# A change to a kernel

A Trainium2 kernel in raw Bass. Each change is traced through the code before it is run; then its result is given, and at the end why.

## The inputs

From the reference program:

~~~python
kernel_name = 'mk_adaln_attn_ffn_d1_seqx_r4_553b1d'
~~~

The reference program's inputs, by name, type and shape:

~~~text
x: float32 [8, 512, 256]
cond_1024: float32 [8, 256]
L0_cond_Wx: float32 [256, 256]
L0_cond_Wh: float32 [256, 256]
L0_cond_b: float32 [256]
L0_attn_A_log: float32 [64]
L0_attn_D: float32 [256]
L0_attn_C_re: float32 [256, 64]
L0_attn_C_im: float32 [256, 64]
L0_attn_log_dt: float32 [256]
L0_cond2_W_f: float32 [256, 256]
L0_cond2_b_f: float32 [256]
L0_cond2_W_i: float32 [256, 256]
L0_cond2_b_i: float32 [256]
L0_cond2_W_h: float32 [256, 256]
L0_cond2_b_h: float32 [256]
L0_ffn_router_w: float32 [256, 16]
L0_ffn_router_b: float32 [16]
L0_ffn_w_gate: float32 [16, 256, 352]
L0_ffn_w_up: float32 [16, 256, 352]
L0_ffn_w_down: float32 [16, 352, 256]
L0_ffn_sw_gate: float32 [256, 352]
L0_ffn_sw_up: float32 [256, 352]
L0_ffn_sw_down: float32 [352, 256]
~~~

## The kernel

This version passes the check below. Parts that the changes do not touch are left out, as marked.

~~~python
from contextlib import ExitStack
import concourse.bass as bass
from concourse import mybir
F32 = mybir.dt.float32
I32 = mybir.dt.int32
BF16 = mybir.dt.bfloat16
F32R = mybir.dt.float32r
ACT = mybir.ActivationFunctionType
ALU = mybir.AluOpType
AX = mybir.AxisListType
P = 128
B, S, D = 8, 512, 256
C = D // P
TB = S // P
R = B * TB
Q = 32
J = P // Q
W = D // J
G = 8
NST = 64
NH = NST // Q
NG = D // J
CG = 4
NCH = NG // CG
NSLOT = 6
IT = S // G // 2
KG = NG // IT
F = 352
FT = [(0, 128), (128, 128), (256, 96)]
NE, K = 16, 2
CAP = int(-(-1.25 * B * S * K // NE))
CT = CAP // P
HALF = CAP // 2
DX = D + 2
XG = 2 * CT * DX
XGP = -(-XG // 8) * 8
EW = 2 * C * F + 3 * D
N = B * S
PIECES = NE
EPS = 1e-8
WARM = 8
GR = 2 * TB
NGR = R // GR
TURNS = [[(0, t, 6, t) for t in range(4)], [(1, t, 7, t) for t in range(4)], [(c, 4, 6, c) for c in range(2)]]
EARLY = 4
AHEAD = EARLY - 1
def build(nc, x_tok, x_steps, h0_rec, h0_gate, wx_d, wh_d, b_rec_d, a_bc_d, a_q_d, dt_bc_d, dt_q_d, c_q_d, d_k_d,
          gate_w, gate_b, router_w, router_b, sh_gate, sh_up, sh_down, ex_gate, ex_up, ex_down,
          ident_d, consts_d, iota_t_d, tri_d, resets_d, iota_e_d, rows_to_d, out):
    k_pad = nc.dram_tensor("k_pad", [D, 2 * P], F32).ap()
    slots_in = nc.dram_tensor("slots_in", [NE * CAP, DX], F32).ap()
    with ExitStack() as ctx:
        def sb(name, shape, dt=F32):
            return ctx.enter_context(nc.sbuf_tensor(name, shape, dt))
        def sem(name):
            return ctx.enter_context(nc.semaphore(name))
        xtok = sb("xtok", [P, R, D])
        brow = sb("brow", [1, D])
        h0r = sb("h0r", [P, C, B])
        h0g = sb("h0g", [P, C, B])
        a_bc = sb("a_bc", [P, NST])
        a_q = sb("a_q", [P, NH])
        dt_bc = sb("dt_bc", [P, NG, J])
        dt_q = sb("dt_q", [P, NG + KG])
        c_q = sb("c_q", [P, NG, NH])
        d_k = sb("d_k", [P, IT])
        dta_q = sb("dta_q", [P, NG + KG, NH])
        lam = sb("lam", [P, NG, NH])
        gb = sb("gb", [P, 3, C])
        rw = sb("rw", [P, C, Q])
        rb = sb("rb", [P, NE])
        ident = sb("ident", [P, P])
# ... lines 73 to 86 left out
        wx = shared.enter_context(nc.sbuf_tensor("wx", [P, C, D], F32))
        wh = shared.enter_context(nc.sbuf_tensor("wh", [P, C, D], F32))
        gw = shared.enter_context(nc.sbuf_tensor("gw", [P, 3, C, D], F32))
        big = shared.enter_context(nc.sbuf_tensor("big", [P, R * D], F32))
        uT = big[:, :].rearrange("p (k t b) -> p k t b", k=C, b=B)
        hidT = big[:, :].rearrange("p (c r t) -> p c r t", c=C, t=P)
        tok = shared.enter_context(nc.sbuf_tensor("tok", [P, R * DX], F32))
        u_tok = tok[:, 0:R * D].rearrange("p (g j r) -> p g j r", j=J, r=R)
        hid_tok = tok[:, :].rearrange("p (r d) -> p r d", d=DX)
        hring = tok[:, 7168:7168 + 2 * G * C * Q].rearrange("p (n k q) -> p n k q", n=2 * G, k=C)
        mid = shared.enter_context(nc.sbuf_tensor("mid", [P, R * D], F32))
        x1T = mid[:, :].rearrange("p (c r t) -> p c r t", c=C, t=P)
        blank = mid[:, 0:CT * DX].rearrange("p (t d) -> p t d", t=CT)
        arena = shared.enter_context(nc.sbuf_tensor("arena", [P, 11776], F32))
        def part(at, shape):
            n = 1
            for s in shape:
                n *= s
            v = arena[:, at:at + n]
            if len(shape) == 2:
                return v.rearrange("p (a b) -> p a b", a=shape[0])
            if len(shape) == 3:
                return v.rearrange("p (a b c) -> p a b c", a=shape[0], b=shape[1])
            if len(shape) == 4:
                return v.rearrange("p (a b c d) -> p a b c d", a=shape[0], b=shape[1], c=shape[2])
            return v
# ... lines 113 to 131 left out
        def in_mid(at):
            return mid[:, at:at + 512]
# ... lines 134 to 136 left out
        up_raw = [[in_mid(4096), in_mid(4608), in_mid(5120)], [in_mid(5632), in_mid(6144), in_mid(6656)],
                  [in_mid(7168), in_mid(7680), wh[:].rearrange("p c d -> p (c d)")]]
        sact3 = [mid[:, at:at + 1536].rearrange("p (f t) -> p f t", f=3) for at in (0, 1536, 3072, 5632)]
        xg = mid[:, 0:XG].rearrange("p (z t d) -> p z t d", z=2, t=CT)
# ... lines 141 to 147 left out
        def place(name, shape, dt=F32R):
            return taken.enter_context(nc.sbuf_tensor(name, shape, dt))
        OLD = 5 * C * D
        place("in_front", [P, OLD + R * D + R * DX], F32)
        ring = place("ring", [P, NSLOT * CG * J * P], F32)
        taken.close()
        taken = ExitStack()
        tiles = [ring[:, n * CG * J * P:(n + 1) * CG * J * P].rearrange("p (g j t) -> p g j t", g=CG, j=J) for n in range(NSLOT)]
        pairs = [ring[:, n * CG * J * P:(n + 2) * CG * J * P].rearrange("p (z g n) -> p z g n", z=2, g=CG) for n in range(0, NSLOT, 2)]
        sw_lo = place("sw_lo", [P, EW])
        place("weights_rest", [P, OLD - EW + R * D + R * DX + 2584], F32)
# ... lines 159 to 187 left out
        GU = 2 * C * F
        def one_back(i, z):
            return i - 1 + z, 1 - z
        def one_on(i, z):
            return i + z, 1 - z
# ... lines 193 to 196 left out
        ps = ctx.enter_context(nc.psum_tensor("ps", [P, 8, 512], F32))
        names = """s_first s_const s_x s_ps0 s_zero s_dtm s_dta s_lam s_kq s_kqe s_kc s_kmm s_kev s_sum s_zt s_h s_xdone s_hist
            s_utr s_uev s_uea s_ust s_pa s_pe s_qe s_tmm s_st s_xc s_qmm s_y s_ytr s_x1 s_c s_out
            s_x1tr s_x1ev s_fmm s_cmm s_fi s_sa s_ic s_ln s_dif s_ex s_hid s_htr s_hev s_hadd s_lg s_z s_e s_cnt s_rank s_idx s_wt
            s_sw s_swhi s_swlo s_gu s_shhi s_shlo s_sahi s_salo s_smm s_ssil s_sact s_sdn s_sacc s_sc s_zf
            s_blank s_rows s_dest s_xtr s_xhi s_xev s_whg s_wlg s_whd s_wld s_emm s_esil s_eact s_ehi s_elo s_edn s_eev""".split()
        sems = {n: sem(n) for n in names}
        (s_first, s_const, s_x, s_ps0, s_zero, s_dtm, s_dta, s_lam, s_kq, s_kqe, s_kc, s_kmm, s_kev, s_sum, s_zt, s_h, s_xdone, s_hist,
         s_utr, s_uev, s_uea, s_ust, s_pa, s_pe, s_qe, s_tmm, s_st, s_xc, s_qmm, s_y, s_ytr, s_x1, s_c, s_out,
         s_x1tr, s_x1ev, s_fmm, s_cmm, s_fi, s_sa, s_ic, s_ln, s_dif, s_ex, s_hid, s_htr, s_hev, s_hadd, s_lg, s_z, s_e, s_cnt, s_rank, s_idx, s_wt,
# ... lines 207 to 211 left out
        s_late = sem("s_late")
        s_tile = [sem("s_tile%d" % n) for n in range(NSLOT)]
        s_yst = [sem("s_yst0"), sem("s_yst1")]
        s_ewg = [sem("s_ewg0"), sem("s_ewg1")]
# ... lines 216 to 218 left out
        first = ((wx, wx_d), (tri, tri_d), (brow, b_rec_d))
        state = ((wh, wh_d), (h0r, h0_rec))
        loads = ((a_q, a_q_d), (dt_q, dt_q_d), (a_bc, a_bc_d),
                 (dt_bc, dt_bc_d), (c_q, c_q_d), (d_k, d_k_d), (consts, consts_d), (iota_t, iota_t_d), (rows_to, rows_to_d))
        late = ((ident, ident_d), (h0g, h0_gate), (gw, gate_w), (gb, gate_b), (rw, router_w), (rb, router_b),
                (resets, resets_d), (iota_e, iota_e_d))
        FIRST_LOADED, STATE_LOADED, LOADED, LATE = 16 * len(first), 16 * len(state), 16 * len(loads), 16 * len(late)
        NT = 2 * C
        def gate_bank(t, q):
            return (2 * t) % 6 + q if q < 2 else 2 + t
        def shared_banks(nf):
            if nf < 3 * AHEAD:
                return ((0, 1), (4, 5), (4, 5))[nf % 3]
            return nf % 2, 2 + nf % 2
        def sums_at(group, t):
            return ps[:, 2 * group + t % 2, t // 2 * W:(t // 2 + 1) * W]
        def u_out(engine, copy, half, done):
            for n in range(half, 2 * C * TB, 2):
                tb, k, bq = n // (2 * C), n // 2 % C, n % 2
                engine.wait_ge(s_utr, n + 1)
                for j in range(J):
                    last = copy(u_tok[:, Q * k:Q * k + Q, j, :].rearrange("p g (b t) -> p g b t", t=TB)[:, :, 4 * bq:4 * bq + 4, tb],
                                ps[:, 2 + n % 4, :].rearrange("p (b j g) -> p j g b", b=4, j=J)[:, j])
                last.then_inc(done, 1)
        @block.sync
        def _(sp):
# ... lines 245 to 248 left out
                sp.dma_start(dst[:], src).then_inc(s_state, 16)
            sp.dma_start(xst[:, 1], x_steps[1]).then_inc(s_xs[1], 16)
            for dst, src in loads:
                sp.dma_start(dst[:], src).then_inc(s_const, 16)
            sp.wait_ge(s_zero, 1)
            sp.dma_start(k_pad[:, 0:P].rearrange("(c p) t -> p c t", p=P), zero[:, 0:C * P].rearrange("p (c t) -> p c t", c=C)).then_inc(s_kst, 16)
            sp.wait_ge(s_kst, 16)
            kv = k_pad[:, P:2 * P].rearrange("(c q j) t -> j c q t", c=J, j=KG)
            def ahead(i, z):
                sp.wait_ge(s_xdone, 2 * i + z + 1)
                sp.dma_start(xst[:, z], x_steps[bass.ds(2 * i + 2 + z, 1)].rearrange("o p k t b -> (o p) k t b")).then_inc(s_xs[z], 16)
            def kernel_home(i):
                sp.wait_ge(s_kev, i + 1)
                for j in range(KG):
                    sp.dma_start(kv[j, :, bass.ds(i, 1)].rearrange("c q t -> (c q) t"), ksb[Q * j:Q * j + J]).then_inc(s_kst, 16)
            sp.wait_ge(s_blank, 1)
            with sp.Fori(0, PIECES) as i:
                ahead(i, 0)
                sp.dma_start(xtok[:, bass.ds(i * (R // PIECES), R // PIECES)], x_tok[:, bass.ds(i * (R // PIECES), R // PIECES)]).then_inc(s_x, 16)
                ahead(i, 1)
                sp.dma_start(slots_in[bass.ds(i * CAP, CAP)].rearrange("(p t) d -> p (t d)", p=P), blank.rearrange("p t d -> p (t d)")).then_inc(s_zf, 16)
                kernel_home(i)
            ahead(PIECES, 0)
            for dst, src in late:
                sp.dma_start(dst[:], src).then_inc(s_late, 16)
            ahead(PIECES, 1)
            kernel_home(PIECES)
            kt = bass.AP(k_pad.tensor, 1, [[1, P], [2 * P * NG, J], [2 * P, NG], [1, P]])
            def toeplitz(s):
                for g in range(CG):
                    sp.dma_start(tiles[s % NSLOT][:, g], kt[:, :, CG * s + g, :]).then_inc(s_tile[s % NSLOT], 16)
            sp.wait_ge(s_kst, 16 + 16 * KG * PIECES + 16 * KG)
            for n, pair in enumerate(pairs):
                at = PIECES + 1 + CG * n
                with sp.Fori(at, at + CG) as i:
                    for z in range(2):
                        ahead(i, z)
                        sp.dma_start(pair[:, z, bass.ds(i - at, 1)].rearrange("p o (j t) -> p (o j) t", j=J),
                                     kt[:, :, bass.ds(i + ((2 * n + z) * CG - at), 1), :].rearrange("p j o t -> p j (o t)")).then_inc(s_tile[2 * n + z], 16)
                    kernel_home(i)
            with sp.Fori(PIECES + 1 + 3 * CG, IT) as i:
                for z in range(2):
                    ahead(i, z)
                kernel_home(i)
            sp.wait_ge(s_kst, 16 + 16 * KG * IT)
            for s in range(NSLOT, NCH):
                sp.wait_ge(s_tmm, s - NSLOT + 1)
                toeplitz(s)
            sp.wait_ge(s_x1, NCH + 2)
            sp.dma_start(swg, sh_gate).then_inc(s_sw, 16)
            sp.dma_start(swu, sh_up).then_inc(s_sw, 16)
            sp.dma_start(swd, sh_down).then_inc(s_sw, 16)
            def gate_up_weights(z, e):
                sp.dma_start(gate_of(ew[:, z]), ex_gate[bass.ds(e, 1)].rearrange("o p c f -> (o p) c f")).then_inc(s_ewg[z], 16)
                sp.dma_start(up_of(ew[:, z]), ex_up[bass.ds(e, 1)].rearrange("o p c f -> (o p) c f")).then_inc(s_ewg[z], 16)
            def down_weights(z, e):
                sp.dma_start(down_of(ew[:, z]), ex_down[bass.ds(e, 1)].rearrange("o p c f -> (o p) c f")).then_inc(s_ewd[z], 16)
            def inputs(z, e):
                sp.dma_start(xg[:, z], slots_in[bass.ds(e * CAP, CAP)].rearrange("(t p) d -> p t d", p=P)).then_inc(s_xg[z], 16)
            sp.wait_ge(s_wt, NGR)
            for z in range(2):
                gate_up_weights(z, z)
                down_weights(z, z)
            def first_sum(b):
                sp.wait_ge(s_sacc, b + 1)
                sp.wait_ge(s_hadd, b + 1)
                sp.dma_start(home[:, TB * b:TB * b + TB], xtok[:, TB * b:TB * b + TB]).then_inc(s_out, 16)
# ... lines 316 to 336 left out
        def _(pool):
            pool.memset(zero[:], 0.0).then_inc(s_zero, 1)
            pool.memset(blank, 0.0).then_inc(s_rows, 1)
            def kernel_args(i):
                d = dta_q[:, bass.ds(KG * i, KG), :].rearrange("p g h -> p (g h)")
                pool.tensor_tensor(kqx, d.unsqueeze(2).to_broadcast([P, KG * NH, P]), iota_t[:].unsqueeze(1).to_broadcast([P, KG * NH, P]), ALU.mult).then_inc(s_kq, 1)
            def power_args(s):
                pool.tensor_tensor(pw[:, s % 2], dt_bc[:, CG * s:CG * s + CG, :].rearrange("p g j -> p (g j)").unsqueeze(2).to_broadcast([P, CG * J, NST]),
                                   a_bc[:].unsqueeze(1).to_broadcast([P, CG * J, NST]), ALU.mult).then_inc(s_pa, 1)
# ... lines 346 to 353 left out
            zeros = zero[:, 0:C * G * B].rearrange("p (k t b) -> p k t b", k=C, b=B)
            def keep(i, half):
                group = hring[:, G * half:G * half + G, :, 0:B][:, ::-1].rearrange("p t k b -> p k t b")
                pool.wait_ge(s_zero, 1)
                pool.wait_ge(s_h, 4 * G * i + 2 * G * half + 2 * G + 2)
                pool.tensor_tensor(uT[:, :, bass.ds(i * (-2 * G) + (S - G - G * half), G), :], group, zeros, ALU.add).then_inc(s_hist, 1)
            with pool.Fori(0, IT) as i:
                keep(i, 0)
# ... lines 362 to 370 left out
            for g in range(NGR):
# ... lines 372 to 375 left out
                for k in range(K):
# ... lines 377 to 380 left out
                    for r in range(GR * g, GR * (g + 1)):
                        pool.indirect_dma_start(out=slots_in[:, :], out_offset=bass.IndirectOffsetOnAxis(ap=idx[:, k, r:r + 1], axis=0),
                                                in_=hid_tok[:, r, :], in_offset=None, bounds_check=NE * CAP - 1, oob_is_err=False).then_inc(s_sc, 16)
            def rows_of(i, z):
                pool.wait_ge(s_xg[z], 16 * i + 16)
                if i > 0:
                    pool.wait_ge(s_yst[z], 16 * CT * i)
                pool.wait_ge(s_zero, 1)
                pool.tensor_copy(share[:, z], xg[:, z, :, D + 1])
                pool.tensor_copy(dest[:, z], xg[:, z, :, D]).then_inc(s_dest, 1)
            def results_home(i, z):
                pool.wait_ge(s_dest, 2 * i + z + 1)
                if i + z > 0:
                    pool.wait_ge(s_yst[1 - z], 16 * CT * (i + z))
                for t in range(CT):
                    pool.wait_ge(s_eev, 10 * i + 5 * z + t + 1)
                    pool.wait_ge(s_zero, 1)
                    pool.indirect_dma_start(out=out[:, :], out_offset=bass.IndirectOffsetOnAxis(ap=dest[:, z, t:t + 1], axis=0),
                                            in_=yo[:, z, t], in_offset=None, bounds_check=N + CAP - 1, oob_is_err=True, compute_op=ALU.add).then_inc(s_yst[z], 16)
            pool.wait_ge(s_smm, 3 * B)
            pool.wait_ge(s_out, 16 * B)
# ... lines 402 to 405 left out
            results_home(NE // 2 - 1, 1)
        @block.tensor
        def _(pe):
            pe.wait_ge(s_zero, 1)
            zero16 = zero[:].bitcast(BF16)
            def keep_up(columns):
                nc.tensor.matmul(ps[:, 6, 0:columns], zero16[:, 0:P], zero16[:, 0:columns], start=True, stop=True)
            def kernel_sums(piece):
                half, h = piece // NH, piece % NH
                at = slice(half * P // 2, (half + 1) * P // 2)
                for j in range(KG):
                    last = nc.tensor.matmul(ps[Q * j:Q * j + J, 4, at], cblk[:, j, h], kqx[:, NH * j + h, at], start=piece == 0, stop=h == NH - 1,
                                            skip_group_check=True, tile_position=(0, Q * j))
                if piece == 2 * NH - 1:
                    last.then_inc(s_kmm, 1)
            def xpart(bank, t):
                for k in range(C):
                    for j in range(J):
                        nc.tensor.matmul(sums_at(bank, t)[Q * j:Q * j + B], xst[:, bank, k, t], wx[:, k, j * W:(j + 1) * W],
                                         start=t < 2 and k == 0, stop=False, skip_group_check=True, tile_position=(0, Q * j))
                for j in range(J):
                    last = nc.tensor.matmul(sums_at(bank, t)[Q * j:Q * j + B], tri[0:1, 1, 0:B], brow[:, j * W:(j + 1) * W],
                                            start=False, stop=False, skip_group_check=True, tile_position=(0, Q * j))
                return last
            for _ in range(WARM):
                keep_up(512)
            pe.wait_ge(s_ps0, 1)
            pe.wait_ge(s_first, FIRST_LOADED)
            pe.wait_ge(s_xs[0], 16)
            for t in range(G):
                last = xpart(0, t)
            last.then_inc(s_xdone, 1)
            def steps(i, bank):
                for t in range(G):
                    n = bank * G + t
                    for k in range(C):
                        pe.wait_ge(s_h, 4 * G * i + 2 * n + k + 1)
                        for j in range(J):
                            last = nc.tensor.matmul(sums_at(bank, t)[Q * j:Q * j + B], hring[:, (n - 1) % (2 * G), k, 0:B], wh[:, k, j * W:(j + 1) * W],
                                                    start=False, stop=True, skip_group_check=True, tile_position=(0, Q * j))
                    last.then_inc(s_sum, 1)
                    if t == 0:
                        pe.wait_ge(s_xs[1 - bank], 16 * i + 16 + 16 * bank)
                    last = xpart(1 - bank, t)
                    if t == G - 1:
                        last.then_inc(s_xdone, 1)
                    if 11 <= n < 11 + 2 * NH:
                        if n == 11:
                            pe.wait_ge(s_ps0, 1)
                            pe.wait_ge(s_kqe, i + 1)
                            pe.wait_ge(s_kc, i + 1)
                        kernel_sums(n - 11)
            pe.wait_ge(s_state, STATE_LOADED)
            with pe.Fori(0, IT) as i:
                for bank in range(2):
                    steps(i, bank)
            pe.wait_ge(s_hist, 2 * IT + 2)
            pe.wait_ge(s_kev, IT)
            pe.wait_ge(s_late, LATE)
            n = 0
            for tb in range(TB):
                for k in range(C):
                    for bq in range(2):
                        if n >= 4:
                            pe.wait_ge((s_uev, s_uea)[n % 2], (n - 4) // 2 + 1)
                        for b in range(4):
                            last = nc.tensor.transpose(ps[:, 2 + n % 4, b * P:(b + 1) * P], uT[:, k, S - (tb + 1) * P:S - tb * P, 4 * bq + b], ident[:])
                        last.then_inc(s_utr, 1)
                        n += 1
            def own_block(s, slot, use, first):
                z = slot % 2
                pe.wait_ge(s_ust, s + 1)
                pe.wait_ge(s_pe, s + 1)
                pe.wait_ge(s_tile[slot], 16 * CG * use + 16 * CG)
                for g in range(CG):
                    if not first and g % 2 == 0:
                        pe.wait_ge(s_y, 2 * s - 3 + g // 2)
                    o = (g % 2) * (P + NST)
                    for j in range(J):
                        nc.tensor.matmul(ps[Q * j:Q * j + Q, 2 * z + g // 2, o:o + P], ust[:, z, g, j], tiles[slot][:, g, j],
                                         start=g % 2 == 0, stop=False, skip_group_check=True, tile_position=(0, Q * j))
                    for j in range(J):
                        last = nc.tensor.matmul(ps[Q * j:Q * j + Q, 2 * z + g // 2, o + P:o + P + NST], ust[:, z, g, j], pw[:, z, J * g + j],
                                                start=False, stop=False, skip_group_check=True, tile_position=(0, Q * j))
                last.then_inc(s_tmm, 1)
            def carried(s, z):
                pe.wait_ge(s_ps0, 1)
                pe.wait_ge(s_xc, s + 1)
                pe.wait_ge(s_qe, s + 1)
                for g in range(CG):
                    o = (g % 2) * (P + NST)
                    for h in range(NH):
                        for j in range(J):
                            last = nc.tensor.matmul(ps[Q * j:Q * j + Q, 2 * z + g // 2, o:o + P], xc[Q * j:Q * j + Q, z, NH * g + h], qx[Q * j:Q * j + Q, z, NH * g + h],
                                                    start=False, stop=True, skip_group_check=True, tile_position=(Q * j, Q * j))
                    if g % 2 == 1:
                        last.then_inc(s_qmm, 1)
            def by_time(s, z):
                pe.wait_ge(s_y, 2 * s + 2)
                pe.wait_ge(s_x1, s + 1)
                for g in range(CG):
                    last = nc.tensor.transpose(ps[:, 4 + z, g * P:(g + 1) * P], ysb[:, z, g], ident[:])
                last.then_inc(s_ytr, 1)
            pe.wait_ge(s_uev, 8)
            pe.wait_ge(s_uea, 8)
            own_block(0, 0, 0, True)
            own_block(1, 1, 0, True)
            carried(0, 0)
            FULL = (NCH - 2) // NSLOT
            with pe.Fori(0, FULL) as i:
                for n in range(NSLOT):
                    slot = (n + 2) % NSLOT
                    own_block(NSLOT * i + n + 2, slot, i + (n + 2) // NSLOT, False)
                    carried(NSLOT * i + n + 1, (n + 1) % 2)
                    by_time(NSLOT * i + n, n % 2)
            for s in range(FULL * NSLOT + 2, NCH + 2):
                if s < NCH:
                    own_block(s, s % NSLOT, s // NSLOT, False)
                if s < NCH + 1:
                    carried(s - 1, (s - 1) % 2)
                by_time(s - 2, s % 2)
            def x1_turned(b):
                for c in range(C):
                    if b == 6:
                        pe.wait_ge(*((s_hev, 3), (s_idx, 1))[c])
                    elif b >= 1:
                        pe.wait_ge(s_x1ev, 2 * (b - 1) + c + 1)
                    for tb in range(TB):
                        last = nc.tensor.transpose(ps[:, 6 + c, tb * P:(tb + 1) * P], xtok[:, 4 * b + tb, c * P:(c + 1) * P], ident[:])
                    last.then_inc(s_x1tr, 1)
            def hid_turned(b):
                pe.wait_ge(s_hid, 2 * b + 2)
                for c in range(C):
# ... lines 539 to 546 left out
                    for tb in range(TB):
                        last = nc.tensor.transpose(ps[:, 6 + c, tb * P:(tb + 1) * P], hidT[:, c, 4 * b + tb, :], ident[:])
                    last.then_inc(s_htr, 1)
            def logits(g):
                if 2 * g + 5 < B:
                    pe.wait_ge(s_x1ev, 2 * (2 * g + 5) + 1)
                else:
                    pe.wait_ge(s_hev, 4 * g - 1)
                pe.wait_ge(s_hid, 4 * g + 4)
                for c in range(C):
                    for j in range(J):
                        last = nc.tensor.matmul(ps[Q * j:Q * j + Q, 6, 0:GR * Q].rearrange("p (r q) -> p r q", q=Q), rw[:, c],
                                                hidT[:, c, GR * g:GR * g + GR, Q * j:Q * j + Q], start=c == 0, stop=c == C - 1,
                                                skip_group_check=True, tile_position=(0, Q * j))
                last.then_inc(s_lg, 1)
            def ranks(g):
                pe.wait_ge(s_cnt, g + 1)
                pe.wait_ge(s_hev, 4 * g + 4)
                for h in range(2):
                    last = nc.tensor.matmul(ps[:, 7, h * GR * NE:(h + 1) * GR * NE], tri[:, h], rt[g][:, 9], start=True, stop=True)
                last.then_inc(s_rank, 1)
            def gate_sum(n, q):
                b, z = n // C, n % C
                for c in range(C):
                    last = nc.tensor.matmul(ps[:, gate_bank(n % NT, q), :], gw[:, q, c, z * P:(z + 1) * P], x1T[:, c, 4 * b:4 * b + 4, :].rearrange("p r t -> p (r t)"), start=c == 0, stop=c == C - 1)
                return last
            def gate_pair(n):
# ... lines 574 to 588 left out
            def candidate(n):
                t = n % NT
                pe.wait_ge(s_fi, 2 * (n - t) + (4 if t < 2 else 6))
                gate_sum(n, 2).then_inc(s_cmm, 1)
            def shared_gate_up(b, f):
# ... lines 594 to 610 left out
                if b >= EARLY and f == 0:
                    pe.wait_ge(s_swlo, 1)
                    pe.wait_ge(s_shlo, b - EARLY + 1)
                for of, bank in zip((gate_of, up_of), shared_banks(3 * b + f)):
                    for c in range(C):
                        parts = ((sw_hi, sh_hi), (sw_hi, sh_lo), (sw_lo, sh_hi)) if b >= EARLY else ((sw, None),)
                        for p, (w, h) in enumerate(parts):
                            v = h[b % 2][:, c] if h else hidT[:, c, 4 * b:4 * b + 4, :].rearrange("p r t -> p (r t)")
                            last = nc.tensor.matmul(ps[0:fw, bank, :], of(w)[:, c, f0:f0 + fw], v, start=c == 0 and p == 0, stop=c == C - 1 and p == len(parts) - 1)
                last.then_inc(s_smm, 1)
            def inputs_turned(i, z, units):
                pe.wait_ge(s_xg[z], 16 * i + 16)
                for u in units:
                    if u == 2:
                        pe.wait_ge(s_xev, 6 * i + 3 * z + 1)
                    for c, t, bank, at in TURNS[u]:
                        last = nc.tensor.transpose(ps[:, bank, at * P:(at + 1) * P], xg[:, z, t, c * P:(c + 1) * P], ident[:])
                    last.then_inc(s_xtr, 1)
            def shared_down(b, turn=None):
# ... lines 630 to 638 left out
                for tb in range(TB):
                    if turn is not None and tb == 2:
                        inputs_turned(*turn, (2,))
                    for f, (f0, fw) in enumerate(FT):
                        for p, (a, w) in enumerate(parts):
                            last = nc.tensor.matmul(ps[:, 4 + tb // 2, (tb % 2) * D:(tb % 2 + 1) * D], a[0:fw, f, tb * P:(tb + 1) * P], down_of(w)[0:fw, f],
                                                    start=f == 0 and p == 0, stop=f == 2 and p == len(parts) - 1)
                last.then_inc(s_sdn, 1)
# ... lines 647 to 687 left out
            def gate_up(i, z, first, units=range(6)):
                pe.wait_ge(s_xev, 6 * i + 3 * z + 3)
                pe.wait_ge(s_wlg, 2 * i + z + 1)
                for m in units:
# ... lines 692 to 697 left out
                    for h, of in enumerate((gate_of, up_of)):
                        for c in range(C):
                            for p, (w, v) in enumerate(((ew_hi[:, z], xgT_hi), (ew_hi[:, z], xgT_lo), (ew_lo[z], xgT_hi))):
                                last = nc.tensor.matmul(ps[0:fw, 2 * h + m % 2, 0:HALF], of(w)[:, c, f0:f0 + fw], v[:, c, hf * HALF:(hf + 1) * HALF],
                                                        start=c == 0 and p == 0, stop=c == C - 1 and p == 2)
                    last.then_inc(s_emm, 1)
            def down(i, z, first, turn=None):
                pe.wait_ge(s_wld, 2 * i + z + 1)
                for t in range(CT):
# ... lines 707 to 711 left out
                    for f, (f0, fw) in enumerate(FT):
                        for p, (a, w) in enumerate(((eact_hi[z], ew_hi[:, z]), (eact_hi[z], ew_lo[z]), (eact_lo[z], ew_hi[:, z]))):
                            last = nc.tensor.matmul(ps[:, 4 + (z + t) % 2, 0:D], a[0:fw, f, t * P:(t + 1) * P], down_of(w)[0:fw, f], start=f == 0 and p == 0, stop=f == 2 and p == 2)
                    last.then_inc(s_edn, 1)
                    if turn is not None and t == 2:
                        inputs_turned(*turn, (2,))
            def expert(i, z, first, second, more):
                if not first:
                    gate_up(i, z, False)
                if more:
                    inputs_turned(*one_on(i, z), (0, 1))
                if first:
                    inputs_turned(*one_on(i, z), (2,))
                else:
                    down(*one_back(i, z), second, one_on(i, z) if more else None)
# ... lines 727 to 729 left out
                shared_gate_up(b + 1, 1)
                if b < B - 2:
                    shared_down(b)
            inputs_turned(0, 0, (0, 1))
            shared_gate_up(B - 1, 2)
            shared_down(B - 2, (0, 0))
            gate_up(0, 0, True)
            shared_down(B - 1)
            for z in range(2):
                expert(0, z, z == 0, z == 1, True)
            with pe.Fori(1, NE // 2 - 1) as i:
                for z in range(2):
                    expert(i, z, False, False, True)
            expert(NE // 2 - 1, 0, False, False, True)
            gate_up(NE // 2 - 1, 1, False, range(4))
            down(NE // 2 - 1, 0, False)
            gate_up(NE // 2 - 1, 1, False, range(4, 6))
            down(NE // 2 - 1, 1, False)
        @block.scalar
        def _(act):
            act.preload_act_table(ACT.Tanh)
            act.wait_ge(s_const, LOADED)
            nc.scalar.activation(a_bc[:], a_bc[:], ACT.Exp).then_inc(s_dtm, 1)
            nc.scalar.activation(a_q[:], a_q[:], ACT.Exp).then_inc(s_dtm, 1)
            nc.scalar.activation(dt_bc[:], dt_bc[:], ACT.Exp).then_inc(s_dtm, 1)
            nc.scalar.activation(dt_q[:], dt_q[:], ACT.Exp).then_inc(s_dtm, 1)
            act.wait_ge(s_dta, 1)
            nc.scalar.activation(lam[:], dta_q[:, 0:NG], ACT.Exp, scale=-float(P)).then_inc(s_lam, 1)
            def steps(i):
                for n in range(2 * G):
                    act.wait_ge(s_sum, 2 * G * i + n + 1)
                    for k in range(C):
                        half = slice(k * Q, (k + 1) * Q)
                        nc.scalar.activation(zt[:, n % 2, half], sums_at(n // G, n % G)[:, half], ACT.Tanh).then_inc(s_zt, 1)
                    if 2 <= n < 2 + KG * NH:
                        if n == 2:
                            act.wait_ge(s_kq, i + 1)
                        last = nc.scalar.activation(kqx[:, n - 2], kqx[:, n - 2], ACT.Exp)
                        if n == 1 + KG * NH:
                            last.then_inc(s_kqe, 1)
            with act.Fori(0, IT) as i:
                steps(i)
            def powers(s):
                act.wait_ge(s_pa, s + 1)
                nc.scalar.activation(pw[:, s % 2], pw[:, s % 2], ACT.Exp, scale=consts[:, 4:5]).then_inc(s_pe, 1)
            def decays(s):
                for g in range(CG):
                    for h in range(NH):
                        last = nc.scalar.activation(qx[:, s % 2, NH * g + h], iota_t[:], ACT.Exp, scale=dta_q[:, CG * s + g, h:h + 1])
                last.then_inc(s_qe, 1)
            powers(0)
            u_out(act, lambda to, v: nc.scalar.activation(to, v, ACT.Copy), 1, s_uea)
            act.wait_ge(s_dta, 1)
            act.wait_ge(s_const, LOADED)
            decays(0)
            powers(1)
            decays(1)
            def sums_out(s, hb):
                z = s % 2
                if s >= 2 and hb == 0:
                    act.wait_ge(s_ytr, s - 1)
                act.wait_ge(s_qmm, 2 * s + hb + 1)
                nc.scalar.activation(ysb[:, z, 2 * hb:2 * hb + 2], ps[:, 2 * z + hb, 0:2 * (P + NST)].rearrange("p (g t) -> p g t", g=2)[:, :, 0:P], ACT.Copy).then_inc(s_y, 1)
# ... lines 793 to 800 left out
            def x1_out(b):
                for c in range(C):
                    act.wait_ge(s_zero, 1)
                    act.wait_ge(s_x1tr, 2 * b + c + 1)
                    nc.scalar.activation(x1T[:, c, bass.ds(TB * b, TB), :], ps[:, 6 + c, :].rearrange("p (r t) -> p r t", r=TB), ACT.Copy).then_inc(s_x1ev, 1)
            def gates(n):
                t, z = n % NT, n % C
                act.wait_ge(s_fmm, n + 1)
                if n >= NT:
                    act.wait_ge(s_hid, n - NT + 1)
                for q in range(2):
                    nc.scalar.activation(gbuf[:, t, q], ps[:, gate_bank(t, q), :], ACT.Sigmoid, bias=gb[:, q, z:z + 1]).then_inc(s_fi, 1)
            def logarithms(n):
                t = n % NT
                act.wait_ge(s_sa, n + 1)
                nc.scalar.activation(gbuf[:, t, 0], gbuf[:, t, 0], ACT.Ln, bias=consts[:, 6:7])
                nc.scalar.activation(gbuf[:, t, 2], gbuf[:, t, 2], ACT.Ln, bias=consts[:, 5:6]).then_inc(s_ln, 1)
            def exponentials(n):
                t = n % NT
                act.wait_ge(s_dif, n + 1)
                nc.scalar.activation(gbuf[:, t, 2], gbuf[:, t, 2], ACT.Exp).then_inc(s_ex, 1)
                total = gbuf[:, t, 3, 0:1]
                nc.scalar.activation(gbuf[:, t, 0, 0:S - 1], gbuf[:, t, 3, 1:S], ACT.Exp, scale=-1.0, bias=total)
                nc.scalar.activation(gbuf[:, t, 0, S - 1:S], total, ACT.Exp).then_inc(s_ex, 1)
            def hid_out(b):
                for c in range(C):
                    act.wait_ge(s_zero, 1)
                    act.wait_ge(s_htr, 2 * b + c + 1)
                    nc.scalar.activation(hid_tok[:, bass.ds(TB * b, TB), c * P:(c + 1) * P], ps[:, 6 + c, :].rearrange("p (r d) -> p r d", r=TB), ACT.Copy).then_inc(s_hev, 1)
            def route_exponentials(g):
                act.wait_ge(s_z, g + 1)
                nc.scalar.activation(rt[g][:, 2], rt[g][:, 1], ACT.Exp).then_inc(s_e, 1)
            def gate_up_out(b, f):
                nf, fw = 3 * b + f, FT[f][1]
                act.wait_ge(s_smm, nf + 1)
                gate, up = shared_banks(nf)
                nc.scalar.activation(gate_raw[b][f][0:fw], ps[0:fw, gate, :], ACT.Copy)
                nc.scalar.activation(up_raw[b][f][0:fw], ps[0:fw, up, :], ACT.Copy).then_inc(s_gu, 1)
# ... lines 839 to 863 left out
            def ahead_silu(nf):
                b, f = nf // 3, nf % 3
                fw = FT[f][1]
                act.wait_ge(s_gu, nf + 1)
                nc.scalar.activation(gate_raw[b][f][0:fw], gate_raw[b][f][0:fw], ACT.Silu).then_inc(s_ssil, 1)
            def shared_silu(nf):
                fw = FT[nf % 3][1]
                act.wait_ge(s_smm, nf + 1)
                if nf >= 3 * EARLY + 2:
                    act.wait_ge(s_salo, nf - 3 * EARLY - 1)
                elif nf >= 3 * AHEAD + 2:
                    act.wait_ge(s_sact, nf - 1)
                nc.scalar.activation(ssil[nf % 2][0:fw], ps[0:fw, shared_banks(nf)[0], :], ACT.Silu).then_inc(s_ssil, 1)
            def gate_up_hi(i, z, part):
                if part == 0:
                    act.wait_ge(s_ewg[z], 32 * i + 32)
                at = (gate_of, up_of)[part]
                last = nc.scalar.activation(at(ew_hi[:, z]), at(ew[:, z]), ACT.Copy)
                if part == 1:
                    last.then_inc(s_whg, 1)
            def down_hi(i, z, wait):
                act.wait_ge(s_ewd[z], 16 * i + 16)
                if wait:
                    act.wait_ge(s_edn, 10 * i + 5 * z - 5)
                nc.scalar.activation(down_of(ew_hi[:, z]), down_of(ew[:, z]), ACT.Copy).then_inc(s_whd, 1)
            def inputs_hi(i, z, units):
                for u in units:
                    act.wait_ge(s_xtr, 6 * i + 3 * z + u + 1)
                    c, t, bank, at = TURNS[u][0]
                    n = len(TURNS[u])
                    if u < 2:
                        ins = nc.scalar.activation(xgT_hi[:, u, 0:n * P], ps[:, bank, 0:n * P], ACT.Copy)
                    else:
                        ins = nc.scalar.activation(xgT_hi[:, :, t * P:(t + 1) * P], ps[:, bank, at * P:(at + n) * P].rearrange("p (c t) -> p c t", c=C), ACT.Copy)
                    ins.then_inc(s_xhi, 1)
            def results_out(i, z, wait, turn=None):
                act.wait_ge(s_dest, 2 * i + z + 1)
                for t in range(CT):
                    act.wait_ge(s_edn, 10 * i + 5 * z + t + 1)
                    if wait and t == 0:
                        act.wait_ge(s_yst[z], 16 * CT * i)
                    nc.scalar.activation(yo[:, z, t], ps[:, 4 + (z + t) % 2, 0:D], ACT.Copy, scale=share[:, z, t:t + 1]).then_inc(s_eev, 1)
                    if turn is not None and t == 2:
                        inputs_hi(*turn, (2,))
            def expert(i, z, first, second, third, more, last=False):
                def product_hi(m):
                    hf, f = m // 3, m % 3
                    fw = FT[f][1]
                    act.wait_ge(s_eact, 12 * i + 6 * z + m + 1)
                    nc.scalar.activation(eact_hi[z][0:fw, f, hf * HALF:(hf + 1) * HALF], eprod[0:fw, m % 2], ACT.Copy).then_inc(s_ehi, 1)
# ... lines 914 to 935 left out
            def shared_hidden_hi(b):
                if b == EARLY:
                    act.wait_ge(s_hid, 2 * B)
                nc.scalar.activation(sh_hi[b % 2][:], hidT[:, :, 4 * b:4 * b + 4, :].rearrange("p c r t -> p c (r t)"), ACT.Copy).then_inc(s_shhi, 1)
            def shared_product_hi(nf):
                b, f = nf // 3, nf % 3
                fw = FT[f][1]
                act.wait_ge(s_sact, nf + 1)
                if f == 0:
                    act.wait_ge(s_sdn, b)
                nc.scalar.activation(sact_hi[0:fw, f], ssil[nf % 2][0:fw], ACT.Copy).then_inc(s_sahi, 1)
# ... lines 947 to 985 left out
        def _(dve):
            chain = [0]
            def link(ins):
                ins.then_inc(s_c, 1)
                chain[0] = chain[0] + 1
                dve.wait_ge(s_c, chain[0])
# ... lines 992 to 994 left out
            dve.wait_ge(s_state, STATE_LOADED)
            nc.vector.tensor_copy(hring[:, 2 * G - 1, :, 0:B], h0r[:]).then_inc(s_h, 2)
            dve.wait_ge(s_const, LOADED)
            dve.wait_ge(s_dtm, 4)
            nc.vector.tensor_tensor(dta_q[:], dt_q[:].unsqueeze(2).to_broadcast([P, NG + KG, NH]), a_q[:].unsqueeze(1).to_broadcast([P, NG + KG, NH]), ALU.mult).then_inc(s_dta, 1)
            def kernel_states(i):
                c = c_q[:, bass.ds(KG * i, KG), :].rearrange("p g h -> p (g h)")
                nc.vector.tensor_tensor(cblk.rearrange("p g h j -> p (g h) j"), c.unsqueeze(2).to_broadcast([P, KG * NH, J]), consts[:, 0:J].unsqueeze(1).to_broadcast([P, KG * NH, J]), ALU.mult).then_inc(s_kc, 1)
            def kernel_out(i):
                dve.wait_ge(s_kmm, i + 1)
                dve.wait_ge(s_kst, 16 * KG * i + 16)
                nc.vector.tensor_scalar(ksb[:, 1:P], ps[:, 4, 1:P], 1.0, None, ALU.mult)
                nc.vector.tensor_tensor(ksb[:, 0:1], ps[:, 4, 0:1], d_k[:, bass.ds(i, 1)], ALU.add).then_inc(s_kev, 1)
            def turn(i, n):
                if n % G == 0:
                    dve.wait_ge(s_hist, 2 * i + n // G + 1)
                for k in range(C):
                    dve.wait_ge(s_zt, 4 * G * i + 2 * n + k + 1)
                    nc.vector.transpose(hring[:, n, k], zt[:, n % 2, k * Q:(k + 1) * Q]).then_inc(s_h, 1)
            def steps(i):
                for n in range(2 * G):
                    turn(i, n)
                    if n == 4:
                        kernel_states(i)
                    if n == 15:
                        kernel_out(i)
# ... lines 1021 to 1023 left out
            def states(s):
                nc.vector.tensor_scalar(ust[:, s % 2].rearrange("p g j r -> p (g j r)"), u_tok[:, CG * s:CG * s + CG].rearrange("p g j r -> p (g j r)"), 1.0, None, ALU.mult).then_inc(s_ust, 1)
# ... lines 1026 to 1039 left out
            def add_x(s):
                dve.wait_ge(s_ytr, s + 1)
                for j in range(J):
                    xv = xtok[:, :, NG * j + CG * s:NG * j + CG * s + CG].rearrange("p r g -> p g r")
                    last = nc.vector.tensor_tensor(xv, ps[:, 4 + s % 2, :].rearrange("p (g j r) -> p j g r", g=CG, j=J)[:, j], xv, ALU.add)
                last.then_inc(s_x1, 1)
# ... lines 1046 to 1058 left out
            def gate_sums(n):
                t = n % NT
                dve.wait_ge(s_fi, 2 * n + 2)
                link(nc.vector.tensor_tensor(gbuf[:, t, 2], gbuf[:, t, 0], gbuf[:, t, 1], ALU.add))
                nc.vector.scalar_tensor_tensor(gbuf[:, t, 0], gbuf[:, t, 2], EPS, gbuf[:, t, 0], ALU.mult, ALU.add).then_inc(s_sa, 1)
            def input_parts(n):
                t, z = n % NT, n % C
                dve.wait_ge(s_cmm, n + 1)
                nc.vector.scalar_tensor_tensor(gbuf[:, t, 1], ps[:, gate_bank(t, 2), :], gb[:, 2, z:z + 1], gbuf[:, t, 1], ALU.add, ALU.mult).then_inc(s_ic, 1)
            def log_sums(n):
                t = n % NT
                v = lambda m: gbuf[:, t, m]
                dve.wait_ge(s_ln, n + 1)
                link(nc.vector.tensor_tensor_scan(v(3)[:, ::-1], v(0)[:, ::-1], v(2)[:, ::-1], 0.0, ALU.add, ALU.subtract))
                nc.vector.tensor_tensor(v(2), v(3), v(2), ALU.subtract).then_inc(s_dif, 1)
            def hidden(n):
                t, b, z = n % NT, n // C, n % C
                v = lambda m: gbuf[:, t, m]
                dve.wait_ge(s_ex, 2 * n + 1)
                dve.wait_ge(s_ic, n + 1)
                link(nc.vector.tensor_tensor(v(2), v(1), v(2), ALU.mult))
                link(nc.vector.tensor_tensor_scan(v(2), v(2), zeros, 0.0, ALU.add, ALU.add))
                dve.wait_ge(s_ex, 2 * n + 2)
                nc.vector.scalar_tensor_tensor(hidT[:, z, 4 * b:4 * b + 4, :].rearrange("p r t -> p (r t)"), v(0), h0g[:, z, b:b + 1], v(2), ALU.mult, ALU.add).then_inc(s_hid, 1)
            def route_logits(g):
                v = lambda m: rt[g][:, m].rearrange("p (r e) -> p r e", e=NE)
                dve.wait_ge(s_lg, g + 1)
                turned = rt[g][:, 10:12].rearrange("p m n -> p (m n)")
                link(nc.vector.transpose(turned, ps[:, 6, 0:GR * Q]))
                link(nc.vector.tensor_tensor(v(0), turned.rearrange("p (r e) -> p r e", e=Q)[:, :, 0:NE], rb[:].unsqueeze(1).to_broadcast([P, GR, NE]), ALU.add))
                link(nc.vector.tensor_reduce(sm[g][:, 0], v(0), AX.X, ALU.max))
                nc.vector.tensor_tensor(v(1), v(0), sm[g][:, 0].unsqueeze(2).to_broadcast([P, GR, NE]), ALU.subtract).then_inc(s_z, 1)
# ... lines 1091 to 1132 left out
            def ahead_products(b):
                for f, (f0, fw) in enumerate(FT):
                    dve.wait_ge(s_ssil, 3 * b + f + 1)
                    nc.vector.tensor_tensor(sact3[b][0:fw, f], gate_raw[b][f][0:fw], up_raw[b][f][0:fw], ALU.mult).then_inc(s_sact, 1)
            def shared_product(nf):
                f, fw = nf % 3, FT[nf % 3][1]
                to = ssil[nf % 2][0:fw] if nf >= 3 * EARLY else sact3[AHEAD][0:fw, f]
                dve.wait_ge(s_ssil, nf + 1)
                nc.vector.tensor_tensor(to, ssil[nf % 2][0:fw], ps[0:fw, shared_banks(nf)[1], :], ALU.mult).then_inc(s_sact, 1)
            def shared_sum(b):
                dve.wait_ge(s_sdn, b + 1)
                if b >= EARLY:
                    dve.wait_ge(s_hadd, b + 1)
                for q in range(2):
                    last = nc.vector.tensor_tensor(xtok[:, 4 * b + 2 * q:4 * b + 2 * q + 2, :], ps[:, 4 + q, :].rearrange("p (r d) -> p r d", r=2), xtok[:, 4 * b + 2 * q:4 * b + 2 * q + 2, :], ALU.add)
                last.then_inc(s_sacc, 1)
            def shared_hidden_lo(b):
                dve.wait_ge(s_shhi, b - EARLY + 1)
                nc.vector.tensor_tensor(sh_lo[b % 2][:], hidT[:, :, 4 * b:4 * b + 4, :].rearrange("p c r t -> p c (r t)"), sh_hi[b % 2][:].bitcast(F32), ALU.subtract).then_inc(s_shlo, 1)
            def add_hidden(b):
                if b < EARLY:
                    dve.wait_ge(s_sacc, b + 1)
                dve.wait_ge(s_hev, 2 * b + 2)
                rows = slice(TB * b, TB * (b + 1))
                nc.vector.tensor_tensor(xtok[:, rows], xtok[:, rows], hid_tok[:, rows, 0:D], ALU.add).then_inc(s_hadd, 1)
# ... lines 1158 to 1181 left out
            def shared_product_lo(nf):
                f, fw = nf % 3, FT[nf % 3][1]
                dve.wait_ge(s_sahi, nf - 3 * EARLY + 1)
                nc.vector.tensor_tensor(sact_lo[0:fw, f], ssil[nf % 2][0:fw], sact_hi[0:fw, f].bitcast(F32), ALU.subtract).then_inc(s_salo, 1)
# ... lines 1186 to 1200 left out
            def gate_up_lo(i, z, part):
                if part == 0:
                    dve.wait_ge(s_whg, 2 * i + z + 1)
                at = (gate_of, up_of)[part]
                last = nc.vector.tensor_tensor(at(ew_lo[z]), at(ew[:, z]), at(ew_hi[:, z]).bitcast(F32), ALU.subtract)
                if part == 1:
                    last.then_inc(s_wlg, 1)
            def down_lo(i, z):
                dve.wait_ge(s_whd, 2 * i + z + 1)
                nc.vector.tensor_tensor(down_of(ew_lo[z]), down_of(ew[:, z]), down_of(ew_hi[:, z]).bitcast(F32), ALU.subtract).then_inc(s_wld, 1)
            def inputs_lo(i, z, units):
                for u in units:
                    tiles = TURNS[u]
                    dve.wait_ge(s_xhi, 6 * i + 3 * z + u + 1)
                    c, t, bank, at = tiles[0]
                    n = len(tiles)
                    if u < 2:
                        ins = nc.vector.tensor_tensor(xgT_lo[:, u, 0:n * P], ps[:, bank, 0:n * P], xgT_hi[:, u, 0:n * P].bitcast(F32), ALU.subtract)
                    else:
                        ins = nc.vector.tensor_tensor(xgT_lo[:, :, t * P:(t + 1) * P], ps[:, bank, at * P:(at + n) * P].rearrange("p (c t) -> p c t", c=C),
                                                      xgT_hi[:, :, t * P:(t + 1) * P].bitcast(F32), ALU.subtract)
                    ins.then_inc(s_xev, 1)
            def expert(i, z, first, more, last=False):
                def product_lo(m):
                    hf, f = m // 3, m % 3
                    fw = FT[f][1]
                    dve.wait_ge(s_ehi, 12 * i + 6 * z + m + 1)
                    at = slice(hf * HALF, (hf + 1) * HALF)
                    nc.vector.tensor_tensor(eact_lo[z][0:fw, f, at], eprod[0:fw, m % 2], eact_hi[z][0:fw, f, at].bitcast(F32), ALU.subtract).then_inc(s_elo, 1)
# ... lines 1230 to 1276 left out
def kernel(x, cond_1024, L0_cond_Wx, L0_cond_Wh, L0_cond_b, L0_attn_A_log, L0_attn_D, L0_attn_C_re, L0_attn_C_im,
# ... lines 1278 to 1284 left out
    def rows(w):
        return np.asarray(w).reshape(C, P, -1).transpose(1, 0, 2)
    def rec(w):
        return np.asarray(w).reshape(J, C, Q, -1).transpose(0, 2, 1, 3).reshape(P, C, -1)
    def down(w):
        w = np.asarray(w)
        w = np.concatenate([w, np.zeros((3 * P - F, D), f32)])
        return w.reshape(3, P, D).transpose(1, 0, 2)
# ... lines 1293 to 1307 left out
    arrays = {
# ... lines 1309 to 1316 left out
        "a_q": np.tile(a_log.reshape(NH, Q).T, (J, 1)),
# ... lines 1318 to 1341 left out
    args = [nc.dram_tensor(n, a.shape, mybir.dt.from_np(a.dtype), kind="ExternalInput").ap() for n, a in arrays.items()]
    out = nc.dram_tensor("out", [N + CAP, D], F32, kind="ExternalOutput").ap()
# ... lines 1344 to 1347 left out
~~~

## The check

Each version is built for the chip and then run in the instruction-level simulator with its race detector on. The run must end, and the outputs must be finite and agree with the reference within bounds. A version can fail by a data race, a semaphore race, a deadlock, NaN or inf, wrong values, a read of memory that it has not written, or a refusal by the build. The simulator fills memory that was never written with NaN and refuses most reads of bytes that still belong to an earlier tile. The race detector takes semaphore waits and drains, with what follows from them, as order. Queue order serves between TensorE's matmuls and transposes, except in the row-tile case below; on another engine it does not order a compute instruction's write after an earlier compute instruction's read, whatever the distance. It also counts as data races, when nothing orders them, two engines on one PSUM bank and 32-partition quadrant, reads included; two matmuls from different row tiles of one tiling mode into one bank and quadrant; and two Pool instructions in which different Q7 cores both read or both write the same 16 partitions, the cores being counted from each operand's start partition. A wait on an engine's compute instruction covers its earlier compute instructions. Most reads of SBUF or PSUM bytes last written under another tensor's name are refused, padding included.

## Change 1, to the kernel above

~~~diff
--- before.py
+++ after.py
@@ -438,12 +438,17 @@
             def steps(i, bank):
                 for t in range(G):
                     n = bank * G + t
-                    for k in range(C):
-                        pe.wait_ge(s_h, 4 * G * i + 2 * n + k + 1)
+                    pe.wait_ge(s_h, 4 * G * i + 2 * n + 1)
+                    for j in range(J):
+                        nc.tensor.matmul(sums_at(bank, t)[Q * j:Q * j + B], hring[:, (n - 1) % (2 * G), 0, 0:B], wh[:, 0, j * W:(j + 1) * W],
+                                         start=False, stop=False, skip_group_check=True, tile_position=(0, Q * j))
+                    pe.wait_ge(s_h, 4 * G * i + 2 * n + 2)
+                    for half in range(2):
                         for j in range(J):
-                            last = nc.tensor.matmul(sums_at(bank, t)[Q * j:Q * j + B], hring[:, (n - 1) % (2 * G), k, 0:B], wh[:, k, j * W:(j + 1) * W],
+                            last = nc.tensor.matmul(sums_at(bank, t)[Q * j:Q * j + B, half * Q:half * Q + Q], hring[:, (n - 1) % (2 * G), 1, 0:B],
+                                                    wh[:, 1, j * W + half * Q:j * W + half * Q + Q],
                                                     start=False, stop=True, skip_group_check=True, tile_position=(0, Q * j))
-                    last.then_inc(s_sum, 1)
+                        last.then_inc(s_sum, 1)
                     if t == 0:
                         pe.wait_ge(s_xs[1 - bank], 16 * i + 16 + 16 * bank)
                     last = xpart(1 - bank, t)
@@ -757,8 +762,8 @@
             nc.scalar.activation(lam[:], dta_q[:, 0:NG], ACT.Exp, scale=-float(P)).then_inc(s_lam, 1)
             def steps(i):
                 for n in range(2 * G):
-                    act.wait_ge(s_sum, 2 * G * i + n + 1)
                     for k in range(C):
+                        act.wait_ge(s_sum, 4 * G * i + 2 * n + k + 1)
                         half = slice(k * Q, (k + 1) * Q)
                         nc.scalar.activation(zt[:, n % 2, half], sums_at(n // G, n % G)[:, half], ACT.Tanh).then_inc(s_zt, 1)
                     if 2 <= n < 2 + KG * NH:
~~~

### Trace

1. The diff has two hunks.
   - Hunk 1, `steps` on `pe`: the loop over `k` is opened up. The k=0 matmuls stay 64 columns wide (W = D // J = 64) and now carry `stop=False`. The k=1 matmuls are split into two column halves of Q = 32, each ending in `last.then_inc(s_sum, 1)`. It touches `ps` banks 0 to 3, `hring`, `wh`, `s_h` and `s_sum`.
   - Hunk 2, `steps` on `act`: the wait moves inside the loop over `k` and becomes `act.wait_ge(s_sum, 4 * G * i + 2 * n + k + 1)`. It touches `s_sum`, the same banks and `zt`.

2. Counting `s_sum`. G = 8 and IT = 512 // 8 // 2 = 32, so a trip has 16 steps and now gives 32 increments where it gave 16.
   - Trip i=0, n=0: half 0 brings 1 and half 1 brings 2; `act` waits for 1, then 2.
   - Trip i=0, n=15: the increments reach 31 and 32, and the waits are 31 and 32.
   - Trip i=16, n=3: the waits are 512+6+1 = 519 and 520; earlier steps gave 16*32 + 6 = 518, so the numbers meet.
   - Trip i=31, n=15: the last wait is 992+32 = 1024, equal to the total of 32*32.
   
   Only `pe` increments it, and the Trainium skill states that matmuls complete in program order, so no different increment can meet a wait. Among the printed lines only `act` waits on `s_sum`.

3. Counting `s_h`. The `dve` engine starts it at 2 through `hring[:, 2 * G - 1, :, 0:B]` with `.then_inc(s_h, 2)`. For i=0, n=0 the new waits are 1 and 2, both met by that. For n=1 they are 3 and 4, which `turn(0, 0)` supplies with k=0 and k=1. For i=31, n=15 they are 992+30+1 = 1023 and 1024, supplied by `turn` of n=14. These are the same numbers as the removed line `4 * G * i + 2 * n + k + 1` gave, so each read of `hring[:, (n - 1) % (2 * G), k, 0:B]` keeps its own producer.

4. Does the chain of engines still close without a cycle? At step n, `pe` needs `turn(n-1)`, `turn` needs `s_zt` from `act`, and `act` needs only `s_sum` of step n. The second half on `pe` waits for nothing from `act`. So there is no circular wait; the `xpart` wait on `s_xs` and the `kernel_sums` waits are unaltered.

5. Values. For half 0 the output is columns 0 to 31 of the 64-column strip, with weights `wh[:, 1, j * W : j * W + 32]`; for half 1 it is columns 32 to 63 with `j * W + 32 : j * W + 64`. The two halves together cover exactly the removed product. All k=0 and k=1 products use `start=False`, so they add where `xpart` wrote earlier with its first matmul. Row j of the group still goes to partitions 32j to 32j+7. The arithmetic is unchanged, and so are the operand types: stationary `hring` slice of 8 columns, moving slice of 32 columns, fp32 output in PSUM. The `lhsT` and `rhs` of the matmuls in `steps` and `xpart` all start at partition 0, as `tile_position=(0, Q * j)` says, so among them no two row tiles meet in a bank.

6. The suspicion: when `act` is released by half 0, what is `pe` doing to the same bank? Take i=0, n=0, so bank=0, t=0. `sums_at(0, 0)` is `ps[:, 0, 0:64]`, in bank 0. The `pe` queue is:
   - k=0, j=0..3, onto bank 0, columns 0 to 63;
   - half 0, j=0..3, onto bank 0, columns 0 to 31; the last one raises `s_sum` to 1;
   - half 1, j=0..3, onto bank 0, columns 32 to 63; the last one raises it to 2.
   
   Between half 0 and half 1 there is no wait at all on `pe`. On `act`, the wait for `s_sum` >= 1 is met by the fourth matmul of half 0, and `nc.scalar.activation(zt[:, n % 2, half], sums_at(n // G, n % G)[:, half], ACT.Tanh)` then reads bank 0, columns 0 to 31, on all 128 partitions, hence all four quadrants.

7. Following step 6. The four matmuls of half 1 write partitions 0-7, 32-39, 64-71 and 96-103 of bank 0: one piece in each quadrant that the Tanh is reading. The columns are disjoint, but the Trainium skill on PSUM says that a TensorE write and a ScalarE access on one bank and quadrant collide even when the columns are disjoint, and that guarding must be by bank and quadrant. The order would have to come from a wait: the `act` read waits for 1, whereas the half 1 matmuls end at 2; and `pe` waits for no `s_zt` or `s_h` raised by that read before issuing half 1. Neither side is ordered before the other.

8. The version before the change did not have this pair: its single `last.then_inc(s_sum, 1)` came after all eight matmuls of the step, so both Tanh reads followed the last write into that bank. The removed line was what held the bank.

9. The other neighbours. While `act` reads step n, `xpart(1 - bank, t)` writes bank 2*(1-bank) + t%2, in the other group; for n=0 that is bank 2, against a read in bank 0. The next step, n=1, writes bank 1. `kernel_sums` uses bank 4. At n=8, bank 2 is summed while `xpart(0, 0)` writes bank 0, and a late read of step 7 is in bank 1. None of these overlaps. For the k=1 read the wait for 2n+2 covers the last half 1 matmul, so that one is clean.

10. Middle and last trips. At i=16, n=3 the bank is 1; released at 519, the read of bank 1 meets the half 1 writes into bank 1 in the same way. At i=31, n=15 it is bank 3. The conflict therefore recurs in all 512 steps, beginning with the first.

11. `zt[:, n % 2, half]` is written again two steps later. `act` at n=2 needs `s_sum` of step 2, whose k=1 matmuls wait for `s_h` of `turn(1)`; those come after `turn(0)` read `zt`. For half 0 the increment also follows the k=1 wait, so this reuse stays ordered.

12. Weighing. The counts, values and chain hold, and nothing printed points to a build refusal. The bank conflict of steps 6 and 7 is unordered on every schedule and is met at the first step of the recurrence. The lines left out cannot add an order between two adjacent printed blocks on `pe`. The forecast is a data race: the Tanh of the first half in PSUM bank 0 against the second-half matmuls into the same bank and quadrants.

Verdict before the run: it fails with a data race (chance of passing: 4 in 100).

### Result

The version failed with a data race.

~~~text
PsumBankConflict: PSUM bank conflict (core 0): Activation READ(ps) and the earlier PE WRITE(ps) both use PSUM bank 0, partitions 0-31, and nothing orders them: the earlier instruction is PE instruction #113 and engine Activation is only synchronized with PE instructions through #112.
Prior Instruction I-1540 :  PE Matmult out=[dt.float32@ps_set+32:[[4096, 8], [1, 32]]] in=[dt.float32@wh_set+288:[[512, 128], [1, 32]], dt.float32@tok_set+8160:[[8256, 128], [1, 8]]] start_tensor_calc=False stop_tensor_calc=True tile_size=(128, 32) tile_position=(0, 0) 
Current Instruction I-4785 : ACT Activation wait:S[s_sum]>=R[Activation_tmp_4782] out=[dt.float32@zt_set:[[128, 128], [1, 32]]] in=[dt.float32@ps_set:[[4096, 128], [1, 32]], 0, 1, 0] func=ActivationFunctionType.Tanh  update:S[s_zt]++1
~~~

## Trying a fix

Steps 6 and 7 found this. PE instruction #113 is the j=0 matmul of half 1, into bank 0, partitions 0-31; Activation is ordered only through #112. The early `s_sum` increment needs separate banks for the halves, with `s_zt` guarding reuse; waiting before half 1 would lose the overlap.

~~~diff
--- before.py
+++ after.py
@@ -231,6 +231,6 @@
                 return ((0, 1), (4, 5), (4, 5))[nf % 3]
             return nf % 2, 2 + nf % 2
-        def sums_at(group, t):
-            return ps[:, 2 * group + t % 2, t // 2 * W:(t // 2 + 1) * W]
+        def sums_at(group, t, half):
+            return ps[:, 2 * group + (t + half) % 2, t // 2 * W + half * Q:t // 2 * W + half * Q + Q]
         def u_out(engine, copy, half, done):
             for n in range(half, 2 * C * TB, 2):
@@ -421,10 +421,12 @@
             def xpart(bank, t):
                 for k in range(C):
+                    for half in range(2):
+                        for j in range(J):
+                            nc.tensor.matmul(sums_at(bank, t, half)[Q * j:Q * j + B], xst[:, bank, k, t], wx[:, k, j * W + half * Q:j * W + half * Q + Q],
+                                             start=t == 0 and k == 0, stop=False, skip_group_check=True, tile_position=(0, Q * j))
+                for half in range(2):
                     for j in range(J):
-                        nc.tensor.matmul(sums_at(bank, t)[Q * j:Q * j + B], xst[:, bank, k, t], wx[:, k, j * W:(j + 1) * W],
-                                         start=t < 2 and k == 0, stop=False, skip_group_check=True, tile_position=(0, Q * j))
-                for j in range(J):
-                    last = nc.tensor.matmul(sums_at(bank, t)[Q * j:Q * j + B], tri[0:1, 1, 0:B], brow[:, j * W:(j + 1) * W],
-                                            start=False, stop=False, skip_group_check=True, tile_position=(0, Q * j))
+                        last = nc.tensor.matmul(sums_at(bank, t, half)[Q * j:Q * j + B], tri[0:1, 1, 0:B], brow[:, j * W + half * Q:j * W + half * Q + Q],
+                                                start=False, stop=False, skip_group_check=True, tile_position=(0, Q * j))
                 return last
             for _ in range(WARM):
@@ -440,11 +442,15 @@
                     n = bank * G + t
                     pe.wait_ge(s_h, 4 * G * i + 2 * n + 1)
-                    for j in range(J):
-                        nc.tensor.matmul(sums_at(bank, t)[Q * j:Q * j + B], hring[:, (n - 1) % (2 * G), 0, 0:B], wh[:, 0, j * W:(j + 1) * W],
-                                         start=False, stop=False, skip_group_check=True, tile_position=(0, Q * j))
+                    for half in (1, 0):
+                        if half == 0:
+                            pe.wait_ge(s_zt, 4 * G * i + 2 * n)
+                        for j in range(J):
+                            nc.tensor.matmul(sums_at(bank, t, half)[Q * j:Q * j + B], hring[:, (n - 1) % (2 * G), 0, 0:B],
+                                             wh[:, 0, j * W + half * Q:j * W + half * Q + Q],
+                                             start=False, stop=False, skip_group_check=True, tile_position=(0, Q * j))
                     pe.wait_ge(s_h, 4 * G * i + 2 * n + 2)
                     for half in range(2):
                         for j in range(J):
-                            last = nc.tensor.matmul(sums_at(bank, t)[Q * j:Q * j + B, half * Q:half * Q + Q], hring[:, (n - 1) % (2 * G), 1, 0:B],
+                            last = nc.tensor.matmul(sums_at(bank, t, half)[Q * j:Q * j + B], hring[:, (n - 1) % (2 * G), 1, 0:B],
                                                     wh[:, 1, j * W + half * Q:j * W + half * Q + Q],
                                                     start=False, stop=True, skip_group_check=True, tile_position=(0, Q * j))
@@ -766,5 +772,5 @@
                         act.wait_ge(s_sum, 4 * G * i + 2 * n + k + 1)
                         half = slice(k * Q, (k + 1) * Q)
-                        nc.scalar.activation(zt[:, n % 2, half], sums_at(n // G, n % G)[:, half], ACT.Tanh).then_inc(s_zt, 1)
+                        nc.scalar.activation(zt[:, n % 2, half], sums_at(n // G, n % G, k), ACT.Tanh).then_inc(s_zt, 1)
                     if 2 <= n < 2 + KG * NH:
                         if n == 2:
~~~

Half 1 now writes the other bank of its group. At the next step, `s_h` frees the bank of the old first half, and `s_zt` at `4 * G * i + 2 * n` frees the other. Each group starts both banks at t=0, so t=1 must not clear them. Remaining risks are a left-out use of `sums_at`, the unseen zeroing and the doubled matmul count; all look small against closed counts and unchanged columns. Chance of passing: 88 in 100.

The patched version passed the check.

The pass confirms that separate banks for the halves, with the `s_zt` wait, order every bank's use while the early `s_sum` increment stays; the patched version was not run on a chip. The patch cures the fault. It gives up one overlap: half 0's k=0 matmuls wait for the previous step's second Tanh. `xpart` and the k=0 products take twice the matmuls. No run tested a hunk alone.

## Why change 1 failed

The deciding rule, from the Trainium skill's PSUM page, is that order is owed per bank and quadrant, not per address. Before the change, `s_sum` rose once, after all eight matmuls of a step, so both Tanh reads followed the step's last write into the bank. By that page the chip would raise `PSUM_COLLISION` where the two overlap in time, and the read would mostly get wrong data.

The trace in hindsight. The forecast was right, and step 7 decided it. Step 4 is wrong in one word: `act` does not need only `s_sum`, since at n=2 it also waits for `s_kq` before it goes on, and `turn` waits for `s_hist` where n % G is 0. The change alters neither wait, and the patched run ended, so the conclusion of step 4 stands. Recounted, `s_sum` reaches 32 per trip and 1024 in all, and the waits 519, 520, 1023 and 1024 fit. The failing run settles the question of step 6, that disjoint columns do not excuse the pair; it does not test steps 9 and 11 by itself. The patched version keeps the two increments per step, so its pass also bears out the counts of steps 2 and 3. It moves the banks, so the neighbours of step 9 remain argued only for the old layout.

To carry over. When a semaphore increment is moved ahead of some of a step's matmuls so that ScalarE or VectorE may start early, check that no later matmul not ordered after that engine's access writes the same PSUM bank and quadrant, even in other columns.
